# A change to a kernel

A Trainium2 kernel in Tile for eight cores. Each change is traced through the code before it is run; then its result is given, and at the end why.

## The inputs

From the reference program:

~~~python
kernel_name = 'mk_macaron_d1_jaxref_r8_b718cc'
~~~

The reference program's inputs, by name, type and shape, before any split over the cores:

~~~text
L0_attn_x: bfloat16 [8, 256, 128]
L0_attn_W_q: bfloat16 [128, 128]
L0_attn_W_k: bfloat16 [128, 128]
L0_attn_W_v: bfloat16 [128, 128]
L0_attn_W_o: bfloat16 [128, 128]
L0_ffn_gate_w: bfloat16 [8, 128]
L0_ffn_shared_gate: bfloat16 [256, 128]
L0_ffn_shared_up: bfloat16 [256, 128]
L0_ffn_shared_down: bfloat16 [128, 256]
L0_ffn_r_gate: bfloat16 [8, 256, 128]
L0_ffn_r_up: bfloat16 [8, 256, 128]
L0_ffn_r_down: bfloat16 [8, 128, 256]
~~~

## The kernel

This version passes the check below.

~~~python
import math
import numpy as np
from concourse import mybir
A = mybir.AluOpType
F = mybir.ActivationFunctionType
X = mybir.AxisListType.X
BF = mybir.dt.bfloat16
F16 = mybir.dt.float16
F32 = mybir.dt.float32
U32 = mybir.dt.uint32
H = 128
NE = 8
EPS = 1e-5
SAFE = (70.0 * 8.0**0.5) ** 2
GROUPS = [list(range(8))]
ET = mybir.EngineType
def input_shard_spec():
    return {"L0_attn_x": (("core_a", "core_b", "hbm"), None, None)}
def _tables():
    import ml_dtypes
    d = np.arange(H) % 8
    freq = np.exp(-math.log(10000.0) * (2.0 * (d // 2)) / 8.0)
    col = np.arange(256)
    pos = 2 * (col % 128) + col // 128
    ang = freq[:, None] * pos[None, :]
    c = np.cos(ang)
    s = np.sin(ang) * np.where(d % 2 == 0, -1.0, 1.0)[:, None]
    sc = 8.0**-0.25
    cs = np.stack([c * sc, c * sc, s * sc, s * sc], axis=1).reshape(H, 4 * 256)
    i = np.arange(H)
    ident = np.eye(H)
    swap = np.eye(H)[i ^ 1]
    block = (i[:, None] // 8 == i[None, :] // 8).astype(np.float64)
    idt = np.concatenate([ident, swap, block], axis=1)
    bf = (idt.astype(ml_dtypes.bfloat16), cs.astype(ml_dtypes.bfloat16))
    jm = np.zeros((H, 4))
    for j in range(4):
        jm[:, j] = (np.arange(H) % 32) // 8 == j
    f32 = np.concatenate([np.arange(H)[:, None], np.zeros((H, 1)), jm, np.zeros((H, 2))], axis=1)
    f32[:, 6:8] = -0.5
    return bf, f32.astype(np.float32)
class Ctx:
    pass
def kernel(tc, ins, outs):
    nc = tc.nc
    V, S, P, T = nc.vector, nc.scalar, nc.gpsimd, nc.tensor
    out = outs[0]
    bf_np, f32_np = _tables()
    id_d = nc.inline_tensor(bf_np[0], name="mk_const_id")
    cb_d = nc.inline_tensor(bf_np[1], name="mk_const_cs")
    cf_d = nc.inline_tensor(f32_np, name="mk_const_f32")
    with tc.sbuf_pool(name="w", bufs=1) as wp:
        k = Ctx()
        def wt(name, shape, dt=BF):
            return wp.tile(shape, dt, name=name)
        k.x = wt("x", [128, 2, H])
        idt = wt("idt", [128, 384])
        cb = wt("cb", [128, 1024])
        cf = wt("cf", [128, 8], F32)
        gw = wt("gw", [8, H])
        sgn = wt("sgn", [128, 2, 128])
        sun = wt("sun", [128, 2, 128])
        sdn = wt("sdn", [128, 256])
        wn = wt("wn", [128, 4, 128])
        sgT = wt("sgT", [128, 1, 256])
        suT = wt("suT", [128, 1, 256])
        sdT = wt("sdT", [128, 2, 128])
        rgT = wt("rgT", [128, 1, 2048])
        ruT = wt("ruT", [128, 1, 2048])
        rdT = wt("rdT", [128, 2, 1024])
        wT = wt("wT", [128, 4, 128])
        xin = ins["L0_attn_x"][:, :, :].rearrange("b t h -> (b t) h")
        nc.sync.dma_start(out=k.x[:], in_=xin.rearrange("(p j) h -> p j h", j=2))
        def tr(t, ap):
            nc.sync.dma_start_transpose(out=t[:], in_=ap)
        tr(ruT, ins["L0_ffn_r_up"][:, :, :].rearrange("e f h -> (e f) h"))
        tr(rgT, ins["L0_ffn_r_gate"][:, :, :].rearrange("e f h -> (e f) h"))
        tr(rdT, ins["L0_ffn_r_down"][:, :, :].rearrange("e h f -> (e h) f"))
        nc.scalar.dma_start(out=idt[:], in_=id_d[:, :])
        nc.scalar.dma_start(out=gw[:], in_=ins["L0_ffn_gate_w"][:, :])
        P.dma_start(out=cf[:], in_=cf_d[:, :])
        nc.scalar.dma_start(out=sgn[:], in_=ins["L0_ffn_shared_gate"][:, :].rearrange("(f p) h -> p f h", p=128))
        nc.scalar.dma_start(out=sun[:], in_=ins["L0_ffn_shared_up"][:, :].rearrange("(f p) h -> p f h", p=128))
        nc.scalar.dma_start(out=sdn[:], in_=ins["L0_ffn_shared_down"][:, :])
        for i, w in enumerate("qkvo"):
            nc.sync.dma_start(out=wn[:, i], in_=ins["L0_attn_W_" + w][:, :])
        nc.sync.dma_start(out=cb[:], in_=cb_d[:, :])
        ident = idt[:, 0:128]
        swap = idt[:, 128:256]
        block = idt[:, 256:384]
        ctab = cb[:, 0:512].rearrange("p (a t) -> p a t", a=2)
        stab = cb[:, 512:1024].rearrange("p (a t) -> p a t", a=2)
        iotap = cf[:, 0:1]
        jmask = cf[:, 2:6]
        mhalf = cf[:, 6:8]
        wqT, wkT, wvT, woT = (wT[:, i] for i in range(4))
        junk = wt("junk", [128, 512])
        V.memset(junk[:], 0.0)
        ones = wt("ones", [128, 128])
        V.memset(ones[:], 1.0)
        vaug = wt("vaug", [128, 2, 16, 9])
        V.memset(vaug[:], 1.0)
        iota = wt("iota", [128, 1024], F16)
        P.iota(iota[:], pattern=[[1, 1024]], base=0, channel_multiplier=0, allow_small_or_imprecise_dtypes=True)
        gwT = wt("gwT", [128, 8])
        nsg = wt("nsg", [128, 8], F32)
        gwc = wt("gwc", [8, 128], F32)
        gws = wt("gws", [8, 1], F32)
        gwn = wt("gwn", [8, 2, 128])
        gwT2 = wt("gwT2", [128, 2, 8])
        wog = wt("wog", [128, 2, 8])
        wsw = wt("wsw", [128, 2, 128])
        m8b = wt("m8b", [128, 2, 8], F32)
        ixb_ = wt("ixb_", [128, 2, 8], U32)
        def warm(dst, n):
            for _ in range(n):
                T.matmul(dst, lhsT=ident, rhs=junk[:], start=True, stop=True, skip_group_check=True)
        def stats(sp, xt, n):
            st = sp.tile([128, 2, 6], F32, name=f"st{n}")
            mv = sp.tile([128, 2, 2], F32, name=f"mv{n}")
            rs = sp.tile([128, 2], F32, name=f"rs{n}")
            nmr = sp.tile([128, 2], F32, name=f"nmr{n}")
            ve = sp.tile([128, 2], F32, name=f"ve{n}")
            for j in range(2):
                V.bn_stats(st[:, j], xt[:, j])
            for j in range(2):
                V.bn_aggr(mv[:, j], st[:, j])
            V.tensor_scalar(ve[:], mv[:, :, 1], EPS, None, A.add)
            P.tensor_tensor(rs[:], ve[:], mhalf, A.pow)
            return mv, rs, nmr
        def normed(sp, xt, mv, rs, nmr, n):
            y = sp.tile([128, 2, H], BF, name=f"y{n}")
            V.scalar_tensor_tensor(nmr[:], mv[:, :, 0], -1.0, rs[:], A.mult, A.mult)
            for j in range(2):
                S.activation(y[:, j], xt[:, j], F.Identity, bias=nmr[:, j : j + 1], scale=rs[:, j : j + 1])
            return y
        def pick(lg, m8, ix):
            for j in range(2):
                V.max(m8[:, j], lg[:, j])
            for j in range(2):
                V.max_index(ix[:, j], m8[:, j], lg[:, j])
        def ffn(xt, n, out_dt):
            first = n == 1
            with tc.sbuf_pool(name=f"f{n}", bufs=1) as sp, tc.psum_pool(name=f"fp{n}", bufs=1, reuse_waits="tile") as pp:
                def ps(name, tag, shape, dt=F32):
                    bufs = {"misc": 1, "xe": 2, "gu": 4, "acc": 1}[tag]
                    return pp.tile(shape, dt, name=f"{name}{n}", tag=tag, bufs=bufs)
                def sb(name, shape, dt=BF):
                    return sp.tile(shape, dt, name=f"{name}{n}")
                acc = ps("acc", "acc", [128, 2, 256])
                accf = acc[:].rearrange("p j t -> p (j t)")
                if first:
                    m8, ix = sb("m8", [128, 2, 8], F32), sb("ix", [128, 2, 8], U32)
                    warm(accf, 5)
                    px = ps("px", "xe", [128, 2, 128], BF)
                    xT = sb("xT", [128, 2, 128])
                    for j in range(2):
                        T.transpose(px[:, j], xt[:, j], ident)
                    S.copy(xT[:], px[:])
                    pg = ps("pg", "misc", [128, 8], BF)
                    T.transpose(pg[:], gw[:], ident[0:8, 0:8])
                else:
                    m8, ix = m8b, ixb_
                mv, rs, nmr = stats(sp, xt, n)
                if first:
                    V.tensor_copy(gwT[:], pg[:])
                    lg = ps("lg", "gu", [128, 3, 8])
                    for j in range(2):
                        T.matmul(lg[:, j], lhsT=xT[:, j], rhs=gwT[:], start=True, stop=True)
                    T.matmul(lg[:, 2], lhsT=ones[:], rhs=gwT[:], start=True, stop=True)
                    L = sb("L", [128, 2, 8], F32)
                    V.tensor_scalar(nsg[:], lg[:, 2], -1.0, None, A.mult)
                    for j in range(2):
                        V.scalar_tensor_tensor(L[:, j], nsg[:], mv[:, j, 0:1], lg[:, j], A.mult, A.add)
                    pick(L, m8, ix)
                key = sb("key", [128, 2], F32)
                idf = sb("idf", [128, 2], F32)
                z = sb("z", [128, 2], F32)
                th = sb("th", [128, 2], F32)
                rss = sb("rss", [128, 2], F32)
                D = sb("D", [128, 2, 1024])
                V.tensor_scalar(key[:], ix[:, :, 0], 128.0, iotap, A.mult, A.add)
                def onehot(q, j):
                    c = slice(q * 512, q * 512 + 512)
                    V.tensor_scalar(D[:, j, c], iota[:, c], key[:, j : j + 1], None, A.is_equal)
                onehot(0, 0)
                onehot(0, 1)
                V.tensor_tensor(z[:], m8[:, :, 0], rs[:], A.mult)
                S.activation(th[:], z[:], F.Tanh, scale=0.5)
                y = normed(sp, xt, mv, rs, nmr, n)
                onehot(1, 0)
                onehot(1, 1)
                V.scalar_tensor_tensor(rss[:], th[:], 1.0, rs[:], A.add, A.mult)
                ys = sb("ys", [128, 2, H])
                for j in range(2):
                    V.tensor_scalar(ys[:, j], xt[:, j], mv[:, j, 0:1], rss[:, j : j + 1], A.subtract, A.mult)
                if first:
                    p1 = ps("p1", "gu", [128, 4, 128], BF)
                    for f in range(2):
                        T.transpose(p1[:, f], sgn[:, f], ident)
                        T.transpose(p1[:, 2 + f], sun[:, f], ident)
                    S.copy(sgT[:, 0], p1[:, 0:2].rearrange("p a b -> p (a b)"))
                    S.copy(suT[:, 0], p1[:, 2:4].rearrange("p a b -> p (a b)"))
                warm(accf, 4)
                pT = ps("pT", "misc", [128, 2, 128], BF)
                yT = sb("yT", [128, 2, 128])
                for j in range(2):
                    T.transpose(pT[:, j], y[:, j], ident)
                S.copy(yT[:], pT[:])
                yTf = yT[:].rearrange("p j t -> p (j t)")
                xe = sb("xe", [128, NE, 2, 128])
                def gather(q):
                    for j in range(2):
                        pe = ps("pe", "xe", [128, 4, 128])
                        T.matmul(pe[:], lhsT=ys[:, j], rhs=D[:, j, q * 512 : q * 512 + 512], start=True, stop=True)
                        dst = xe[:, q * 4 : q * 4 + 4, j]
                        if j == 0:
                            S.activation(dst, pe[:], F.Copy, scale=0.5)
                        else:
                            V.tensor_scalar(dst, pe[:], 0.5, None, A.mult)
                gather(0)
                gather(1)
                V.tensor_copy(idf[:], ix[:, :, 0])
                dg = sb("dg", [128, 2, 128])
                for j in range(2):
                    V.tensor_scalar(dg[:, j], ident, idf[:, j : j + 1], None, A.mult)
                gs = ps("gs", "gu", [128, 2, 256])
                us = ps("us", "gu", [128, 2, 256])
                for f in range(2):
                    T.matmul(gs[:, f], lhsT=sgT[:, 0, f * 128 : f * 128 + 128], rhs=yTf, start=True, stop=True)
                for f in range(2):
                    T.matmul(us[:, f], lhsT=suT[:, 0, f * 128 : f * 128 + 128], rhs=yTf, start=True, stop=True)
                ss = sb("ss", [128, 2, 256])
                us_ = sb("us_", [128, 2, 256])
                hs = sb("hs", [128, 2, 256])
                S.activation(ss[:], gs[:], F.Silu)
                S.copy(us_[:], us[:])
                P.tensor_tensor(hs[:], ss[:], us_[:], A.mult)
                def expand(w, f):
                    t = ps("r", "gu", [128, 256])
                    for e in range(NE):
                        c = e * 256 + f * 128
                        T.matmul(
                            t[:], lhsT=w[:, 0, c : c + 128], rhs=xe[:, e].rearrange("p j t -> p (j t)"),
                            start=(e == 0), stop=(e == NE - 1),
                        )
                    return t
                ixs = sb("ixs", [128, 256])
                M = sb("M", [128, NE, 256])
                h = sb("h", [128, 2, 256])
                sg = sb("sg", [128, 2, 256])
                hm = sb("hm", [128, NE, 2, 256])
                def down(w, lh, last=False):
                    for j in range(2):
                        T.matmul(
                            acc[:, j, 0:128], lhsT=lh[:, j * 128 : j * 128 + 128], rhs=w,
                            start=down.first, stop=last, skip_group_check=True,
                        )
                        down.first = False
                down.first = True
                order = [0, 1, 6, 2, 3, 4, 7, 5]
                pool_e = (6, 7)
                for f in range(2):
                    g = expand(rgT, f)
                    S.activation(sg[:, f], g[:], F.Silu)
                    if f == 0:
                        ixb = ps("ixb", "misc", [128, 2, 128])
                        for j in range(2):
                            T.matmul(ixb[:, j], lhsT=ones[:], rhs=dg[:, j], start=True, stop=True)
                        V.tensor_copy(ixs[:], ixb[:].rearrange("p j t -> p (j t)"))
                        for e in range(NE):
                            V.tensor_scalar(M[:, e], ixs[:], float(e), None, A.is_equal)
                    u = expand(ruT, f)
                    if f == 1:
                        if first:
                            prep_late(ps)
                        for fs in range(2):
                            down(sdT[:, fs], hs[:, fs])
                        for e in range(NE):
                            down(rdT[:, 0, e * 128 : e * 128 + 128], hm[:, e, 0])
                    V.tensor_tensor(h[:, f], sg[:, f], u[:], A.mult)
                    for e in order:
                        eng = P if e in pool_e else V
                        eng.tensor_tensor(hm[:, e, f], h[:, f], M[:, e], A.mult)
                for e in order:
                    down(rdT[:, 1, e * 128 : e * 128 + 128], hm[:, e, 1], e == order[-1])
                if first:
                    finish_late()
                xo = wt(f"xo{n}", [128, 2, H], out_dt)
                for j in range(2):
                    V.scalar_tensor_tensor(xo[:, j], acc[:, j, 0:128], 0.5, xt[:, j], A.mult, A.add)
            return xo
        late = {}
        def prep_sd(ps):
            pass
        def prep_late(ps):
            p2 = ps("p2", "xe", [128, 6, 128], BF)
            p3 = ps("p3", "xe", [128, 2, 128])
            for f in range(2):
                T.transpose(p2[:, f], sdn[:, f * 128 : f * 128 + 128], ident)
            for i in range(4):
                T.transpose(p2[:, 2 + i], wn[:, i], ident)
            for i in range(2):
                T.matmul(p3[:, i], lhsT=wn[:, i], rhs=swap, start=True, stop=True)
            S.copy(sdT[:], p2[:, 0:2])
            late.update(p2=p2, p3=p3)
        def finish_late():
            S.copy(wT[:], late["p2"][:, 2:6])
            S.copy(wsw[:], late["p3"][:])
        def gate_late(pp):
            V.tensor_reduce(gws[:], gw[:], X, A.add)
            V.tensor_scalar(gws[:], gws[:], 1.0 / H, None, A.mult)
            V.tensor_scalar(gwc[:], gw[:], gws[:], None, A.subtract)
            V.tensor_copy(gwn[:, 0], gwc[:])
            V.tensor_tensor(gwn[:, 1], gwc[:], gwn[:, 0], A.subtract)
            pg = pp.tile([128, 2, 8], BF, name="pg2", tag="m", bufs=2)
            for i in range(2):
                T.transpose(pg[:, i], gwn[:, i], ident[0:8, 0:8])
            V.tensor_copy(gwT2[:], pg[:])
            pw = pp.tile([128, 8], F32, name="pwog", tag="m", bufs=2)
            for i in range(2):
                T.matmul(pw[:], lhsT=wn[:, 3], rhs=gwT2[:, i], start=(i == 0), stop=(i == 1))
            V.tensor_copy(wog[:, 0], pw[:])
            V.tensor_tensor(wog[:, 1], pw[:], wog[:, 0], A.subtract)
        def attn(xt):
            n = 2
            with tc.sbuf_pool(name="at", bufs=1) as sp, tc.psum_pool(name="ap", bufs=1, reuse_waits="tile") as pp:
                def sb(name, shape, dt=BF):
                    return sp.tile(shape, dt, name=f"a_{name}")
                def ps(name, tag, shape, dt=F32):
                    return pp.tile(shape, dt, name=f"p_{name}", tag=tag, bufs={"s": 3, "m": 2}[tag])
                t1, t2, q, sq = (sb(nm, [128, 2, 256]) for nm in ("t1", "t2", "q", "sq"))
                km = sb("km", [128, 4, 256])
                E = sb("E", [128, 4, 4, 2, 256])
                a = sb("a", [128, 2, H])
                mv, rs, nmr = stats(sp, xt, n)
                y = normed(sp, xt, mv, rs, nmr, n)
                pT = ps("yT", "m", [128, 2, 128], BF)
                yT = sb("yT", [128, 2, 128])
                pab = ps("pab", "s", [128, 2, 2, 256])
                warm(pab[:, 0].rearrange("p a b -> p (a b)"), 3)
                for j in range(2):
                    T.transpose(pT[:, j], y[:, j], ident)
                    V.tensor_copy(yT[:, j], pT[:, j])
                yTf = yT[:].rearrange("p j t -> p (j t)")
                for i, w in enumerate((wqT, wkT)):
                    T.matmul(pab[:, 0, i], lhsT=w, rhs=yTf, start=True, stop=True)
                for i in range(2):
                    T.matmul(pab[:, 1, i], lhsT=wsw[:, i], rhs=yTf, start=True, stop=True)
                pv = ps("pv", "m", [128, 2, 128])
                for j in range(2):
                    T.matmul(pv[:, j], lhsT=yT[:, j], rhs=wvT, start=True, stop=True)
                S.activation(sq[:], pab[:, 0], F.Square)
                n2 = ps("n2", "m", [128, 2, 256])
                T.matmul(n2[:].rearrange("p a t -> p (a t)"), lhsT=block, rhs=sq[:].rearrange("p a t -> p (a t)"), start=True, stop=True)
                S.copy(vaug[:, :, :, 0:8], pv[:].rearrange("p j (h d) -> p j h d", d=8))
                V.tensor_tensor(t1[:], ctab, pab[:, 0], A.mult)
                V.tensor_tensor(t2[:], stab, pab[:, 1], A.mult)
                nm2 = sb("nm2", [128, 2], F32)
                pr = sb("pr", [128, 1], F32)
                bad = sb("bad", [128, 1])
                jms = sb("jms", [128, 4], F32)
                V.tensor_reduce(nm2[:], n2[:], X, A.max)
                V.tensor_tensor(q[:], t1[:], t2[:], A.add)
                V.tensor_tensor(pr[:], nm2[:, 0:1], nm2[:, 1:2], A.mult)
                V.scalar_tensor_tensor(jms[:], pr[:].broadcast_to([128, 4]), SAFE, jmask, A.is_le, A.mult)
                for j in range(4):
                    V.tensor_scalar(km[:, j], q[:, 1], jms[:, j : j + 1], None, A.mult)
                V.tensor_scalar(bad[:], pr[:], SAFE, None, A.is_le)
                o = ps("o", "m", [128, 2, 16, 9])
                begun = [True]
                def scores(j, gp):
                    st = ps("st", "s", [128, 2, 2, 256])
                    for i in range(2):
                        for gg in range(2):
                            r = 32 * (2 * gp + gg)
                            T.matmul(
                                st[:, gg, i], lhsT=km[r : r + 32, j, i * 128 : i * 128 + 128],
                                rhs=q[r : r + 32, 0], start=True, stop=True, tile_position=(r, 0),
                            )
                    S.activation(E[:, j, 2 * gp : 2 * gp + 2], st[:], F.Exp)
                def values(j, gp):
                    for gg in range(2):
                        g = 2 * gp + gg
                        for lt in range(2):
                            for i in range(2):
                                T.matmul(
                                    o[:, lt, 4 * g + j], lhsT=E[:, j, g, i, lt * 128 : lt * 128 + 128],
                                    rhs=vaug[:, i, 4 * g + j], start=begun[0], stop=(i == 1), skip_group_check=True,
                                )
                                begun[0] = False
                units = [(j, gp) for j in range(4) for gp in range(2)]
                for u in range(2):
                    scores(*units[u])
                hi = sb("xhi", [128, 2, 128])
                lo = sb("xlo", [128, 2, 128])
                xT = sb("xT", [128, 4, 128])
                flag = sb("flag", [1, 1], mybir.dt.int32)
                for u in range(8):
                    if u + 2 < 8:
                        scores(*units[u + 2])
                    if u == 0:
                        gate_late(pp)
                    if u == 2:
                        pf = ps("flag", "m", [1, 1])
                        T.matmul(pf[:], lhsT=bad[:], rhs=ones[:, 0:1], start=True, stop=True)
                        V.tensor_scalar(flag[:], pf[:], 128.0, None, A.subtract)
                    if u == 3:
                        V.tensor_copy(hi[:], xt[:])
                        V.tensor_tensor(lo[:], xt[:], hi[:], A.subtract)
                        px = ps("px", "m", [128, 4, 128], BF)
                        for j in range(2):
                            T.transpose(px[:, j], hi[:, j], ident)
                            T.transpose(px[:, 2 + j], lo[:, j], ident)
                        V.tensor_copy(xT[:], px[:])
                    values(*units[u])
                lg = ps("lg", "m", [128, 2, 8])
                lgf = [True]
                def lmm(j, lhsT, rhs, stop=False):
                    T.matmul(lg[:, j], lhsT=lhsT, rhs=rhs, start=lgf[0], stop=stop, skip_group_check=True)
                    lgf[0] = False
                for j in range(2):
                    lmm(j, xT[:, j], gwT2[:, 0])
                    lmm(j, xT[:, j], gwT2[:, 1])
                    lmm(j, xT[:, 2 + j], gwT2[:, 0])
                ri = sb("ri", [128, 2, 16], F32)
                V.reciprocal(ri[:], o[:, :, :, 8])
                V.tensor_tensor(
                    a[:].rearrange("p j (h d) -> p j h d", d=8), o[:, :, :, 0:8],
                    ri[:, :, :, None].broadcast_to([128, 2, 16, 8]), A.mult,
                )
                rv = nc.values_load(flag[:], min_val=-128, max_val=0)
                with tc.If(rv < 0):
                    exact(sb, ps, q, a)
                pT = ps("aT", "s", [128, 2, 128], BF)
                aT = sb("aT", [128, 2, 128])
                for j in range(2):
                    T.transpose(pT[:, j], a[:, j], ident)
                V.tensor_copy(aT[:], pT[:])
                po = ps("wo", "s", [128, 2, 128])
                for j in range(2):
                    T.matmul(po[:, j], lhsT=aT[:, j], rhs=woT, start=True, stop=True)
                for j in range(2):
                    lmm(j, aT[:, j], wog[:, 0])
                    lmm(j, aT[:, j], wog[:, 1], True)
                xo = wt("x2", [128, 2, H], F32)
                for j in range(2):
                    V.tensor_tensor(xo[:, j], xt[:, j], po[:, j], A.add)
                pick(lg, m8b, ixb_)
            return xo
        def exact(sb, ps, q, a):
            km = sb("xkm", [128, 4, 256])
            o = sb("xo", [128, 2, 16, 9], F32)
            nm = sb("xnm", [128, 1], F32)
            pr = sb("xpr", [128, 2, 128])
            prT = sb("xprT", [128, 2, 128])
            ri = sb("xri", [128, 2, 16], F32)
            for j in range(4):
                V.tensor_scalar(km[:, j], q[:, 1], jmask[:, j : j + 1], None, A.mult)
            for lt in range(2):
                for j in range(4):
                    for g in range(4):
                        hd = 4 * g + j
                        st = ps("xst", "s", [128, 256])
                        T.matmul(
                            st[:], lhsT=q[32 * g : 32 * g + 32, 0, lt * 128 : lt * 128 + 128],
                            rhs=km[32 * g : 32 * g + 32, j], start=True, stop=True, tile_position=(32 * g, 0),
                        )
                        V.tensor_reduce(nm[:], st[:], X, A.max, negate=True)
                        S.activation(pr[:], st[:].rearrange("p (i t) -> p i t", i=2), F.Exp, bias=nm[:])
                        pt = ps("xpt", "s", [128, 2, 128], BF)
                        for i in range(2):
                            T.transpose(pt[:, i], pr[:, i], ident)
                        V.tensor_copy(prT[:], pt[:])
                        po = ps("xpo", "s", [128, 9])
                        for i in range(2):
                            T.matmul(po[:], lhsT=prT[:, i], rhs=vaug[:, i, hd], start=(i == 0), stop=(i == 1))
                        V.tensor_copy(o[:, lt, hd], po[:])
            V.reciprocal(ri[:], o[:, :, :, 8])
            V.tensor_tensor(
                a[:].rearrange("p j (h d) -> p j h d", d=8), o[:, :, :, 0:8],
                ri[:, :, :, None].broadcast_to([128, 2, 16, 8]), A.mult,
            )
        with tc.manual_schedule(engines={ET.PE, ET.Activation, ET.DVE, ET.Pool}):
            x1 = ffn(k.x, 1, F32)
            x2 = attn(x1)
            x3 = ffn(x2, 3, BF)
            gate = P.nop()
        tc.hold_ready_signals(GROUPS, gate.ins)
        every = wt("every", [128, 8, 256])
        with tc.collective(replica_groups=GROUPS, shared_outs=[every[:]], sems=1) as cc:
            (recv,) = cc.sems
            cc.remote_dma_broadcast_einops(
                every[:], x3[:].rearrange("p j h -> p (j h)"), remote_sem=recv, repeat="R p f -> S p R f"
            )
            cc.wait_inc(recv, 16, acquire=[every[:]])
        nc.sync.dma_start(out=out[:, :, :].rearrange("r (p j) h -> p r (j h)", j=2), in_=every[:])
~~~

## The check

Each version is built for the chip and then run in the instruction-level simulator with its race detector on. The run must end, and the outputs must be finite and agree with the reference within bounds. A version can fail by a data race, a semaphore race, a deadlock, NaN or inf, wrong values, a read of memory that it has not written, or a refusal by the build. The simulator fills memory that was never written with NaN and refuses most reads of bytes that still belong to an earlier tile. Tile gives a tile its slot at its first write; tiles of one tag take their slots in the order in which the code first writes them, while other ready work may be reordered; a deadlock over slots is found when the kernel is built.

## Change 1, to the kernel above

~~~diff
--- before.py
+++ after.py
@@ -1,5 +1,6 @@
 import math
 import numpy as np
+import concourse.bass as bass
 from concourse import mybir
 A = mybir.AluOpType
 F = mybir.ActivationFunctionType
@@ -32,29 +33,27 @@
     swap = np.eye(H)[i ^ 1]
     block = (i[:, None] // 8 == i[None, :] // 8).astype(np.float64)
     idt = np.concatenate([ident, swap, block], axis=1)
-    bf = (idt.astype(ml_dtypes.bfloat16), cs.astype(ml_dtypes.bfloat16))
     jm = np.zeros((H, 4))
     for j in range(4):
         jm[:, j] = (np.arange(H) % 32) // 8 == j
-    f32 = np.concatenate([np.arange(H)[:, None], np.zeros((H, 1)), jm, np.zeros((H, 2))], axis=1)
-    f32[:, 6:8] = -0.5
-    return bf, f32.astype(np.float32)
+    cols = np.concatenate([np.arange(H)[:, None], np.zeros((H, 1)), jm, np.full((H, 2), -0.5)], axis=1)
+    idt = np.concatenate([idt, cols], axis=1)
+    return idt.astype(ml_dtypes.bfloat16), cs.astype(ml_dtypes.bfloat16)
 class Ctx:
     pass
 def kernel(tc, ins, outs):
     nc = tc.nc
     V, S, P, T = nc.vector, nc.scalar, nc.gpsimd, nc.tensor
     out = outs[0]
-    bf_np, f32_np = _tables()
-    id_d = nc.inline_tensor(bf_np[0], name="mk_const_id")
-    cb_d = nc.inline_tensor(bf_np[1], name="mk_const_cs")
-    cf_d = nc.inline_tensor(f32_np, name="mk_const_f32")
+    id_np, cs_np = _tables()
+    id_d = nc.inline_tensor(id_np, name="mk_const_id")
+    cb_d = nc.inline_tensor(cs_np, name="mk_const_cs")
     with tc.sbuf_pool(name="w", bufs=1) as wp:
         k = Ctx()
         def wt(name, shape, dt=BF):
             return wp.tile(shape, dt, name=name)
         k.x = wt("x", [128, 2, H])
-        idt = wt("idt", [128, 384])
+        idt = wt("idt", [128, 392])
         cb = wt("cb", [128, 1024])
         cf = wt("cf", [128, 8], F32)
         gw = wt("gw", [8, H])
@@ -77,8 +76,7 @@
         tr(rgT, ins["L0_ffn_r_gate"][:, :, :].rearrange("e f h -> (e f) h"))
         tr(rdT, ins["L0_ffn_r_down"][:, :, :].rearrange("e h f -> (e h) f"))
         nc.scalar.dma_start(out=idt[:], in_=id_d[:, :])
-        nc.scalar.dma_start(out=gw[:], in_=ins["L0_ffn_gate_w"][:, :])
-        P.dma_start(out=cf[:], in_=cf_d[:, :])
+        P.dma_start(out=gw[:], in_=ins["L0_ffn_gate_w"][:, :])
         nc.scalar.dma_start(out=sgn[:], in_=ins["L0_ffn_shared_gate"][:, :].rearrange("(f p) h -> p f h", p=128))
         nc.scalar.dma_start(out=sun[:], in_=ins["L0_ffn_shared_up"][:, :].rearrange("(f p) h -> p f h", p=128))
         nc.scalar.dma_start(out=sdn[:], in_=ins["L0_ffn_shared_down"][:, :])
@@ -96,6 +94,8 @@
         wqT, wkT, wvT, woT = (wT[:, i] for i in range(4))
         junk = wt("junk", [128, 512])
         V.memset(junk[:], 0.0)
+        preload = wt("preload", [128, 1], F32)
+        S.activation(preload[:], junk[:, 0:1], F.Silu)
         ones = wt("ones", [128, 128])
         V.memset(ones[:], 1.0)
         vaug = wt("vaug", [128, 2, 16, 9])
@@ -112,10 +112,13 @@
         wsw = wt("wsw", [128, 2, 128])
         m8b = wt("m8b", [128, 2, 8], F32)
         ixb_ = wt("ixb_", [128, 2, 8], U32)
-        def warm(dst, n):
+        def warm(dst, n, rhs=None):
             for _ in range(n):
-                T.matmul(dst, lhsT=ident, rhs=junk[:], start=True, stop=True, skip_group_check=True)
-        def stats(sp, xt, n):
+                T.matmul(
+                    dst, lhsT=junk[:, 0:128], rhs=junk[:] if rhs is None else rhs,
+                    start=True, stop=True, skip_group_check=True,
+                )
+        def stats(sp, xt, n, on_act=False):
             st = sp.tile([128, 2, 6], F32, name=f"st{n}")
             mv = sp.tile([128, 2, 2], F32, name=f"mv{n}")
             rs = sp.tile([128, 2], F32, name=f"rs{n}")
@@ -126,7 +129,11 @@
             for j in range(2):
                 V.bn_aggr(mv[:, j], st[:, j])
             V.tensor_scalar(ve[:], mv[:, :, 1], EPS, None, A.add)
-            P.tensor_tensor(rs[:], ve[:], mhalf, A.pow)
+            if on_act:
+                S.activation(nmr[:], ve[:], F.Ln)
+                S.activation(rs[:], nmr[:], F.Exp, scale=-0.5)
+            else:
+                P.tensor_tensor(rs[:], ve[:], mhalf, A.pow)
             return mv, rs, nmr
         def normed(sp, xt, mv, rs, nmr, n):
             y = sp.tile([128, 2, H], BF, name=f"y{n}")
@@ -159,10 +166,12 @@
                     S.copy(xT[:], px[:])
                     pg = ps("pg", "misc", [128, 8], BF)
                     T.transpose(pg[:], gw[:], ident[0:8, 0:8])
+                    warm(accf, 1)
                 else:
                     m8, ix = m8b, ixb_
                 mv, rs, nmr = stats(sp, xt, n)
                 if first:
+                    V.tensor_copy(cf[:], idt[:, 384:392])
                     V.tensor_copy(gwT[:], pg[:])
                     lg = ps("lg", "gu", [128, 3, 8])
                     for j in range(2):
@@ -179,15 +188,21 @@
                 th = sb("th", [128, 2], F32)
                 rss = sb("rss", [128, 2], F32)
                 D = sb("D", [128, 2, 1024])
-                V.tensor_scalar(key[:], ix[:, :, 0], 128.0, iotap, A.mult, A.add)
                 def onehot(q, j):
                     c = slice(q * 512, q * 512 + 512)
                     V.tensor_scalar(D[:, j, c], iota[:, c], key[:, j : j + 1], None, A.is_equal)
+                def gate_score():
+                    V.tensor_tensor(z[:], m8[:, :, 0], rs[:], A.mult)
+                    S.activation(th[:], z[:], F.Tanh, scale=0.5)
+                    return normed(sp, xt, mv, rs, nmr, n)
+                if first:
+                    y = gate_score()
+                V.tensor_scalar(key[:], ix[:, :, 0], 128.0, iotap, A.mult, A.add)
+                V.tensor_copy(idf[:], ix[:, :, 0])
                 onehot(0, 0)
                 onehot(0, 1)
-                V.tensor_tensor(z[:], m8[:, :, 0], rs[:], A.mult)
-                S.activation(th[:], z[:], F.Tanh, scale=0.5)
-                y = normed(sp, xt, mv, rs, nmr, n)
+                if not first:
+                    y = gate_score()
                 onehot(1, 0)
                 onehot(1, 1)
                 V.scalar_tensor_tensor(rss[:], th[:], 1.0, rs[:], A.add, A.mult)
@@ -195,13 +210,17 @@
                 for j in range(2):
                     V.tensor_scalar(ys[:, j], xt[:, j], mv[:, j, 0:1], rss[:, j : j + 1], A.subtract, A.mult)
                 if first:
-                    p1 = ps("p1", "gu", [128, 4, 128], BF)
+                    warm(accf, 3)
+                    p1 = ps("p1", "gu", [128, 6, 128], BF)
                     for f in range(2):
                         T.transpose(p1[:, f], sgn[:, f], ident)
                         T.transpose(p1[:, 2 + f], sun[:, f], ident)
+                        T.transpose(p1[:, 4 + f], sdn[:, f * 128 : f * 128 + 128], ident)
                     S.copy(sgT[:, 0], p1[:, 0:2].rearrange("p a b -> p (a b)"))
                     S.copy(suT[:, 0], p1[:, 2:4].rearrange("p a b -> p (a b)"))
-                warm(accf, 4)
+                    late["p1"] = p1
+                warm(accf, 3, D[:, 1, 0:512])
+                warm(accf, 2, D[:, 1, 512:1024])
                 pT = ps("pT", "misc", [128, 2, 128], BF)
                 yT = sb("yT", [128, 2, 128])
                 for j in range(2):
@@ -220,7 +239,6 @@
                             V.tensor_scalar(dst, pe[:], 0.5, None, A.mult)
                 gather(0)
                 gather(1)
-                V.tensor_copy(idf[:], ix[:, :, 0])
                 dg = sb("dg", [128, 2, 128])
                 for j in range(2):
                     V.tensor_scalar(dg[:, j], ident, idf[:, j : j + 1], None, A.mult)
@@ -264,6 +282,8 @@
                     g = expand(rgT, f)
                     S.activation(sg[:, f], g[:], F.Silu)
                     if f == 0:
+                        if first:
+                            S.copy(sdT[:], late["p1"][:, 4:6])
                         ixb = ps("ixb", "misc", [128, 2, 128])
                         for j in range(2):
                             T.matmul(ixb[:, j], lhsT=ones[:], rhs=dg[:, j], start=True, stop=True)
@@ -272,12 +292,10 @@
                             V.tensor_scalar(M[:, e], ixs[:], float(e), None, A.is_equal)
                     u = expand(ruT, f)
                     if f == 1:
-                        if first:
-                            prep_late(ps)
+                        for e in order:
+                            down(rdT[:, 0, e * 128 : e * 128 + 128], hm[:, e, 0])
                         for fs in range(2):
                             down(sdT[:, fs], hs[:, fs])
-                        for e in range(NE):
-                            down(rdT[:, 0, e * 128 : e * 128 + 128], hm[:, e, 0])
                     V.tensor_tensor(h[:, f], sg[:, f], u[:], A.mult)
                     for e in order:
                         eng = P if e in pool_e else V
@@ -285,43 +303,31 @@
                 for e in order:
                     down(rdT[:, 1, e * 128 : e * 128 + 128], hm[:, e, 1], e == order[-1])
                 if first:
-                    finish_late()
+                    prep_late(ps)
                 xo = wt(f"xo{n}", [128, 2, H], out_dt)
                 for j in range(2):
                     V.scalar_tensor_tensor(xo[:, j], acc[:, j, 0:128], 0.5, xt[:, j], A.mult, A.add)
             return xo
         late = {}
-        def prep_sd(ps):
-            pass
         def prep_late(ps):
-            p2 = ps("p2", "xe", [128, 6, 128], BF)
-            p3 = ps("p3", "xe", [128, 2, 128])
-            for f in range(2):
-                T.transpose(p2[:, f], sdn[:, f * 128 : f * 128 + 128], ident)
-            for i in range(4):
-                T.transpose(p2[:, 2 + i], wn[:, i], ident)
-            for i in range(2):
-                T.matmul(p3[:, i], lhsT=wn[:, i], rhs=swap, start=True, stop=True)
-            S.copy(sdT[:], p2[:, 0:2])
-            late.update(p2=p2, p3=p3)
-        def finish_late():
-            S.copy(wT[:], late["p2"][:, 2:6])
-            S.copy(wsw[:], late["p3"][:])
-        def gate_late(pp):
             V.tensor_reduce(gws[:], gw[:], X, A.add)
             V.tensor_scalar(gws[:], gws[:], 1.0 / H, None, A.mult)
             V.tensor_scalar(gwc[:], gw[:], gws[:], None, A.subtract)
             V.tensor_copy(gwn[:, 0], gwc[:])
             V.tensor_tensor(gwn[:, 1], gwc[:], gwn[:, 0], A.subtract)
-            pg = pp.tile([128, 2, 8], BF, name="pg2", tag="m", bufs=2)
+            p2 = ps("p2", "xe", [128, 4, 128], BF)
+            p3 = ps("p3", "xe", [128, 2, 128])
+            pg = ps("pg2", "misc", [128, 2, 8], BF)
+            for i in range(4):
+                T.transpose(p2[:, i], wn[:, i], ident)
+            for i in range(2):
+                T.matmul(p3[:, i], lhsT=wn[:, i], rhs=swap, start=True, stop=True)
             for i in range(2):
                 T.transpose(pg[:, i], gwn[:, i], ident[0:8, 0:8])
-            V.tensor_copy(gwT2[:], pg[:])
-            pw = pp.tile([128, 8], F32, name="pwog", tag="m", bufs=2)
-            for i in range(2):
-                T.matmul(pw[:], lhsT=wn[:, 3], rhs=gwT2[:, i], start=(i == 0), stop=(i == 1))
-            V.tensor_copy(wog[:, 0], pw[:])
-            V.tensor_tensor(wog[:, 1], pw[:], wog[:, 0], A.subtract)
+            S.activation(preload[:], ones[:, 0:1], F.Ln)
+            S.copy(wT[:], p2[:])
+            S.copy(wsw[:], p3[:])
+            S.copy(gwT2[:], pg[:])
         def attn(xt):
             n = 2
             with tc.sbuf_pool(name="at", bufs=1) as sp, tc.psum_pool(name="ap", bufs=1, reuse_waits="tile") as pp:
@@ -333,40 +339,47 @@
                 km = sb("km", [128, 4, 256])
                 E = sb("E", [128, 4, 4, 2, 256])
                 a = sb("a", [128, 2, H])
-                mv, rs, nmr = stats(sp, xt, n)
-                y = normed(sp, xt, mv, rs, nmr, n)
+                mv, rs, nmr = stats(sp, xt, n, on_act=True)
+                pab = [ps(f"pab{i}", "s", [128, 2, 256]) for i in range(2)]
+                junkp = pab[0][:].rearrange("p a b -> p (a b)")
+                pw = ps("wog", "m", [128, 8])
                 pT = ps("yT", "m", [128, 2, 128], BF)
                 yT = sb("yT", [128, 2, 128])
-                pab = ps("pab", "s", [128, 2, 2, 256])
-                warm(pab[:, 0].rearrange("p a b -> p (a b)"), 3)
+                y = sb("y", [128, 2, H])
+                warm(junkp, 5)
+                for i in range(2):
+                    T.matmul(pw[:], lhsT=wn[:, 3], rhs=gwT2[:, i], start=(i == 0), stop=(i == 1))
+                V.tensor_copy(wog[:, 0], pw[:])
+                V.tensor_tensor(wog[:, 1], pw[:], wog[:, 0], A.subtract)
+                for j in range(2):
+                    V.tensor_scalar(y[:, j], xt[:, j], mv[:, j, 0:1], rs[:, j : j + 1], A.subtract, A.mult)
+                warm(junkp, 5)
                 for j in range(2):
                     T.transpose(pT[:, j], y[:, j], ident)
-                    V.tensor_copy(yT[:, j], pT[:, j])
+                V.tensor_copy(yT[:], pT[:])
                 yTf = yT[:].rearrange("p j t -> p (j t)")
                 for i, w in enumerate((wqT, wkT)):
-                    T.matmul(pab[:, 0, i], lhsT=w, rhs=yTf, start=True, stop=True)
+                    T.matmul(pab[0][:, i], lhsT=w, rhs=yTf, start=True, stop=True)
                 for i in range(2):
-                    T.matmul(pab[:, 1, i], lhsT=wsw[:, i], rhs=yTf, start=True, stop=True)
+                    T.matmul(pab[1][:, i], lhsT=wsw[:, i], rhs=yTf, start=True, stop=True)
                 pv = ps("pv", "m", [128, 2, 128])
                 for j in range(2):
                     T.matmul(pv[:, j], lhsT=yT[:, j], rhs=wvT, start=True, stop=True)
-                S.activation(sq[:], pab[:, 0], F.Square)
+                S.activation(sq[:], pab[0][:], F.Square)
                 n2 = ps("n2", "m", [128, 2, 256])
                 T.matmul(n2[:].rearrange("p a t -> p (a t)"), lhsT=block, rhs=sq[:].rearrange("p a t -> p (a t)"), start=True, stop=True)
                 S.copy(vaug[:, :, :, 0:8], pv[:].rearrange("p j (h d) -> p j h d", d=8))
-                V.tensor_tensor(t1[:], ctab, pab[:, 0], A.mult)
-                V.tensor_tensor(t2[:], stab, pab[:, 1], A.mult)
+                V.tensor_tensor(t2[:], stab, pab[1][:], A.mult)
+                V.tensor_tensor(t1[:], ctab, pab[0][:], A.mult)
                 nm2 = sb("nm2", [128, 2], F32)
-                pr = sb("pr", [128, 1], F32)
-                bad = sb("bad", [128, 1])
-                jms = sb("jms", [128, 4], F32)
+                safe = sb("safe", [128, 1], F32)
+                safeb = sb("safeb", [128, 1])
                 V.tensor_reduce(nm2[:], n2[:], X, A.max)
                 V.tensor_tensor(q[:], t1[:], t2[:], A.add)
-                V.tensor_tensor(pr[:], nm2[:, 0:1], nm2[:, 1:2], A.mult)
-                V.scalar_tensor_tensor(jms[:], pr[:].broadcast_to([128, 4]), SAFE, jmask, A.is_le, A.mult)
+                V.tensor_scalar(safe[:], nm2[:, 0:1], nm2[:, 1:2], SAFE, A.mult, A.is_le)
                 for j in range(4):
-                    V.tensor_scalar(km[:, j], q[:, 1], jms[:, j : j + 1], None, A.mult)
-                V.tensor_scalar(bad[:], pr[:], SAFE, None, A.is_le)
+                    V.tensor_scalar(km[:, j], q[:, 1], jmask[:, j : j + 1], safe[:], A.mult, A.mult)
+                V.tensor_copy(safeb[:], safe[:])
                 o = ps("o", "m", [128, 2, 16, 9])
                 begun = [True]
                 def scores(j, gp):
@@ -378,7 +391,12 @@
                                 st[:, gg, i], lhsT=km[r : r + 32, j, i * 128 : i * 128 + 128],
                                 rhs=q[r : r + 32, 0], start=True, stop=True, tile_position=(r, 0),
                             )
-                    S.activation(E[:, j, 2 * gp : 2 * gp + 2], st[:], F.Exp)
+                    if (j, gp) == (3, 1):
+                        for gg in range(2):
+                            S.activation(E[:, j, 2 * gp + gg], st[:, gg], F.Exp)
+                        S.activation(preload[:], junk[:, 0:1], F.Silu)
+                    else:
+                        S.activation(E[:, j, 2 * gp : 2 * gp + 2], st[:], F.Exp)
                 def values(j, gp):
                     for gg in range(2):
                         g = 2 * gp + gg
@@ -400,14 +418,13 @@
                     if u + 2 < 8:
                         scores(*units[u + 2])
                     if u == 0:
-                        gate_late(pp)
+                        V.tensor_copy(hi[:], xt[:])
+                        V.tensor_tensor(lo[:], xt[:], hi[:], A.subtract)
                     if u == 2:
                         pf = ps("flag", "m", [1, 1])
-                        T.matmul(pf[:], lhsT=bad[:], rhs=ones[:, 0:1], start=True, stop=True)
+                        T.matmul(pf[:], lhsT=safeb[:], rhs=ones[:, 0:1], start=True, stop=True)
                         V.tensor_scalar(flag[:], pf[:], 128.0, None, A.subtract)
                     if u == 3:
-                        V.tensor_copy(hi[:], xt[:])
-                        V.tensor_tensor(lo[:], xt[:], hi[:], A.subtract)
                         px = ps("px", "m", [128, 4, 128], BF)
                         for j in range(2):
                             T.transpose(px[:, j], hi[:, j], ident)
@@ -443,39 +460,38 @@
                 for j in range(2):
                     lmm(j, aT[:, j], wog[:, 0])
                     lmm(j, aT[:, j], wog[:, 1], True)
+                junkp = ps("warm", "s", [128, 2, 256])
+                warm(junkp[:].rearrange("p a b -> p (a b)"), 6)
                 xo = wt("x2", [128, 2, H], F32)
                 for j in range(2):
                     V.tensor_tensor(xo[:, j], xt[:, j], po[:, j], A.add)
                 pick(lg, m8b, ixb_)
             return xo
         def exact(sb, ps, q, a):
-            km = sb("xkm", [128, 4, 256])
+            kh = sb("xkh", [128, 256])
             o = sb("xo", [128, 2, 16, 9], F32)
             nm = sb("xnm", [128, 1], F32)
             pr = sb("xpr", [128, 2, 128])
             prT = sb("xprT", [128, 2, 128])
             ri = sb("xri", [128, 2, 16], F32)
-            for j in range(4):
-                V.tensor_scalar(km[:, j], q[:, 1], jmask[:, j : j + 1], None, A.mult)
-            for lt in range(2):
-                for j in range(4):
-                    for g in range(4):
-                        hd = 4 * g + j
-                        st = ps("xst", "s", [128, 256])
+            with tc.For_i(0, 16) as hd:
+                V.tensor_tensor(kh[:], q[:, 1], block[:, bass.ds(hd * 8, 1)].broadcast_to([128, 256]), A.mult)
+                for lt in range(2):
+                    st = ps("xst", "s", [128, 256])
+                    T.matmul(st[:], lhsT=q[:, 0, lt * 128 : lt * 128 + 128], rhs=kh[:], start=True, stop=True)
+                    V.tensor_reduce(nm[:], st[:], X, A.max, negate=True)
+                    S.activation(pr[:], st[:].rearrange("p (i t) -> p i t", i=2), F.Exp, bias=nm[:])
+                    pt = ps("xpt", "s", [128, 2, 128], BF)
+                    for i in range(2):
+                        T.transpose(pt[:, i], pr[:, i], ident)
+                    V.tensor_copy(prT[:], pt[:])
+                    po = ps("xpo", "s", [128, 9])
+                    for i in range(2):
                         T.matmul(
-                            st[:], lhsT=q[32 * g : 32 * g + 32, 0, lt * 128 : lt * 128 + 128],
-                            rhs=km[32 * g : 32 * g + 32, j], start=True, stop=True, tile_position=(32 * g, 0),
+                            po[:], lhsT=prT[:, i], rhs=vaug[:, i, bass.ds(hd, 1), :].rearrange("p a d -> p (a d)"),
+                            start=(i == 0), stop=(i == 1),
                         )
-                        V.tensor_reduce(nm[:], st[:], X, A.max, negate=True)
-                        S.activation(pr[:], st[:].rearrange("p (i t) -> p i t", i=2), F.Exp, bias=nm[:])
-                        pt = ps("xpt", "s", [128, 2, 128], BF)
-                        for i in range(2):
-                            T.transpose(pt[:, i], pr[:, i], ident)
-                        V.tensor_copy(prT[:], pt[:])
-                        po = ps("xpo", "s", [128, 9])
-                        for i in range(2):
-                            T.matmul(po[:], lhsT=prT[:, i], rhs=vaug[:, i, hd], start=(i == 0), stop=(i == 1))
-                        V.tensor_copy(o[:, lt, hd], po[:])
+                    V.tensor_copy(o[:, lt, bass.ds(hd, 1), :].rearrange("p a d -> p (a d)"), po[:])
             V.reciprocal(ri[:], o[:, :, :, 8])
             V.tensor_tensor(
                 a[:].rearrange("p j (h d) -> p j h d", d=8), o[:, :, :, 0:8],
~~~

### Trace

1. Hunks in order.
 - Import of bass, for `bass.ds`.
 - `_tables`: the eight f32 columns join `idt` as bf16, 392 columns wide; the f32 inline tensor goes.
 - Loads: `P.dma_start(out=cf[:], ...)` is removed; `gw` moves to the Pool queue.
 - New tile `preload` [128,1] F32 with a Silu.
 - `warm` takes `junk` as lhsT and an optional rhs.
 - `stats` gains `on_act` (Ln, then Exp).
 - ffn: one more warm; `V.tensor_copy(cf[:], idt[:, 384:392])` after `stats`; `gate_score` order; `idf` earlier; p1 grows to 6 slices; warms on `D`; the `sdT` copy and `down` order move.
 - `prep_late` absorbs `gate_late`; p2, p3 and pg2 use tags xe, xe and misc.
 - attn: pab is split, pw comes earlier, `y` is made on Vector, `safe` replaces `pr`/`bad`, the last Exp is split, and a warm tile is added.
 - `exact`: a `For_i` over 16 heads.

2. Values in the table. Does bf16 spoil the columns? The row index 0..127 fits in 8 significant bits, jm is 0/1, and -0.5 is a power of two. All are exact. The concatenation is [128,384] with [128,8], giving 392 columns, and `idt` is [128, 392]. The slices `idt[:, 0:128]`, 128:256 and 256:384 are unchanged. Shapes agree.

3. Who writes `cf` now? The removed DMA was its only writer in the old code, issued before any compute. The new code has one writer, `V.tensor_copy(cf[:], idt[:, 384:392])`. Its readers go through views: `iotap = cf[:, 0:1]`, `jmask = cf[:, 2:6]`, `mhalf = cf[:, 6:8]`. Making the views reads nothing.

4. First reader. `ffn(k.x, 1, F32)` runs first, with n=1 and first=True. Its lines in order are: `warm(accf, 5)`, px transposes, `S.copy(xT[:], px[:])`, pg, `warm(accf, 1)`, then `mv, rs, nmr = stats(sp, xt, n)`. Here `on_act` keeps its default False. Inside `stats` are bn_stats twice, bn_aggr twice, the `ve` add, and then the else branch: `P.tensor_tensor(rs[:], ve[:], mhalf, A.pow)`. That reads `cf[:, 6:8]`. Only after `stats` returns does `if first:` reach `V.tensor_copy(cf[:], ...)`.

5. Could the copy still come first in time? Dependencies are taken from the order in which the code issues accesses. At the pow there is no earlier write of `cf`, so no read-after-write edge exists. The later Vector copy gets a write-after-read edge on the pow and therefore waits for it. The edge that does form holds the write behind the read. The block also runs under `tc.manual_schedule(engines={... DVE, Pool})`. No other line writes `cf`: the inline f32 tensor is gone and nothing memsets it. On every schedule the Pool pow reads bytes that nobody has written, in a tile that has not had its first write and so has no slot.

6. What would that read give? Never-written SBUF is NaN in the simulator, so `rs` would be NaN, and then `z`, `th` and `y`. The access itself is met before any of those results, as a read of unwritten memory, whether at build or in the run. This is the finding.

7. The remaining places. `preload` reads `junk[:, 0:1]` after `V.memset(junk[:], 0.0)`. The memset is written first in code, so the edge exists.

8. The new `warm` matmuls use `junk[:, 0:128]` as lhsT and `D[:, 1, 0:512]` as rhs. D's halves for j=1 are written by `onehot(0, 1)` and `onehot(1, 1)` before them. The output `accf` is 512 fp32, one bank. Later `down` starts with start=True at its first matmul, which clears the bits of the bank, and the rest write columns 0:128 of each j. Is j=1 left set by a warm? The first matmul clears the whole bank, as the Trainium skill's PSUM page states for `first_mm`, so j=1 overwrites. This holds.

9. Tag gu with 4 bufs in the first ffn: lg, p1, gs, us, r(g,0), r(u,0), r(g,1), r(u,1). r(g,0) takes lg's slot. r(u,0) needs any one of gs, us, r(g,0) or p1 released. The last reader of p1 is `S.copy(sdT[:], late["p1"][:, 4:6])`, issued at f==0 before `u = expand(ruT, f)`, behind only the Silu of g. There is no cycle. p1 is 6*128*2 = 1536 bytes, within one bank.

10. `prep_late`: p2 (1 KiB) and p3 (1 KiB) take the two xe slots after the four pe tiles, whose readers are done earlier in the code. pg2 takes misc after ixb, read by `V.tensor_copy(ixs[:], ...)`. `gwT2`, `wT` and `wsw` are written here before attn reads them. `wog` is written in attn before `lmm` reads it.

11. attn, tag m with 2 bufs: wog, yT, pv, n2, o, flag, px, lg. Each predecessor's reader precedes in code: wog is read by two Vector lines before yT's copy, pv by `S.copy(vaug...)` before `o` is first written, and n2 by the reduce before flag. Tag s: 3 slots of 4096 bytes are 6 banks, with m 2 more, 8 in all. `safe` has one pointer scalar and one immediate; `km` has two F32 pointers, so their dtypes match.

12. `exact`: `block[:, bass.ds(hd * 8, 1)]` is column 8*hd, the mask of head hd's eight rows; for hd=0, 1 and 15 the columns are 0, 8 and 120. Masking k over 128 rows gives the same scores. `o` is written for both lt at all 16 heads. How a loop nested in the If is handled cannot be seen in the printed lines, but it comes long after step 4.

13. Weighing. The `mhalf` read before the `cf` copy is certain on every schedule and lies in the first microseconds of compute. Nothing else found competes with it. NaN would be its consequence if the access were let through, and a builder refusal of an unallocated tile is the other way it might be reported. The forecast is a read of never-written memory.

Verdict before the run: it reads memory that it has not written, or goes out of bounds (chance of passing: 3 in 100).

### Result

The version read memory that it had not written, or went out of bounds.

~~~text
concourse.bass_interp.WorkerFailure: Worker process crashed during simulation: 1 (exit code 1), 2 (exit code 1), 3 (exit code 1), 4 (exit code 1), 5 (exit code 1), 6 (exit code 1), 7 (exit code 1), 8 (exit code 1)
Worker 1 raised RuntimeError: Attempt to read data for sbuf tensor cf_100 (id: 9) accessed memory that's uninitialized
(The other workers' errors are in this exception's `raised`, and on stderr.)
~~~

## Trying a fix

Steps 4 and 5 of the trace found this fault: the tensor `cf_100` in the message is `cf`, whose columns 6:8 the Pool pow in `stats` reads through `mhalf` ahead of the only write. The copy must precede `stats`, after the `idt` load.

~~~diff
--- before.py
+++ after.py
@@ -168,9 +168,9 @@
                     T.transpose(pg[:], gw[:], ident[0:8, 0:8])
                     warm(accf, 1)
+                    V.tensor_copy(cf[:], idt[:, 384:392])
                 else:
                     m8, ix = m8b, ixb_
                 mv, rs, nmr = stats(sp, xt, n)
                 if first:
-                    V.tensor_copy(cf[:], idt[:, 384:392])
                     V.tensor_copy(gwT[:], pg[:])
                     lg = ps("lg", "gu", [128, 3, 8])
~~~

The copy now fills all eight columns of `cf` before the pow, `iotap` and `jmask` are read, so Tile orders each reader behind it. It waits only for the `idt` load, which closes no cycle. The table values are exact in bf16. What remains at risk is what the first fault hid: the `For_i` inside the If, the longer life of `p1`, and the new Ln and Exp values. Chance of passing: 85 in 100.

The patched version passed the check.

The pass confirms that the order of the `cf` copy and the pow was the fault, and that the longer life of `p1` and the new Ln and Exp pass the check too. The `For_i` inside the If was built, but the pass does not show whether the inputs made `rv < 0`, so it does not show that the loop ran. The version was not run on a chip. The patch cures the fault. It makes the first `stats` stand behind the copy, and so behind the `idt` load, on Vector. Giving the exponent its own tile, filled by a memset, would also mend it.

## Why change 1 failed

Tile draws dependencies in code order, so outside a `For_i` loop a write to a tile that stands after a read of the same bytes can only be held behind it and never supplies its value. This follows from the order of the lines. Before the change, `P.dma_start(out=cf[:], in_=cf_d[:, :])`, issued before any compute, protected the pow. The message does not name the instruction; the pow is the first use of `cf` in the code.

A chip would be harmed too (not run): by the code's order the pow would take whatever bytes lay in SBUF as its exponent, so `rs` would be wrong unless those bytes happened to hold -0.5.

The trace in hindsight. The forecast was right, by the right cause. Steps 3 to 5 decided it. Step 4's order is printed and holds. Step 5's "has no slot" was drawn from the rule of first writes, but it did not make the build refuse: the message shows that the read reached memory in the run and that the simulator, not the build, objected. That also settles step 6's doubt whether it would be met at build or in the run. Step 12 left the nested loop open. The failing run reached the simulator, so the build accepted the loop, and the patched version, which keeps it, passed; neither result shows that the loop was run.

To carry over. When a constant tile's load is replaced by a copy placed later, list every view of the tile and find the first reader in issue order, including reads inside helper functions called before the copy.
